# A change to a kernel

A Trainium2 kernel in raw Bass. Each change is traced through the code before it is run; then its result is given, and at the end why.

## The inputs

From the reference program:

~~~python
kernel_name = 'mk_vit_tower_d1_tok_img1024_r4_3bfeac'
~~~

The reference program's inputs, by name, type and shape:

~~~text
x: float32 [16, 4, 128, 256]
L0_tok_w1: float32 [32, 128]
L0_tok_b1: float32 [32]
L0_tok_w2: float32 [512, 32]
L0_tok_b2: float32 [512]
L0_attn_W_qkv: float32 [768, 256]
L0_attn_b_qkv: float32 [768]
L0_attn_W_o: float32 [256, 256]
L0_attn_b_o: float32 [256]
L0_ffn_gate_w: float32 [64, 256]
L0_ffn_gate_bias: float32 [64]
L0_ffn_eg_w: float32 [64, 128, 256]
L0_ffn_eu_w: float32 [64, 128, 256]
L0_ffn_ed_w: float32 [64, 256, 128]
L0_ffn_sg_w: float32 [256, 256]
L0_ffn_su_w: float32 [256, 256]
L0_ffn_sd_w: float32 [256, 256]
~~~

## The kernel

This version passes the check below. Parts that the changes do not touch are left out, as marked.

~~~python
import concourse.bass as bass
from concourse import mybir
from contextlib import ExitStack
F32 = mybir.dt.float32
BF16 = mybir.dt.bfloat16
I32 = mybir.dt.int32
ALU = mybir.AluOpType
ACT = mybir.ActivationFunctionType
AX = mybir.AxisListType.X
SP, PE, POOL = mybir.EngineType.SP, mybir.EngineType.PE, mybir.EngineType.Pool
SCALAR, VECTOR = mybir.EngineType.Activation, mybir.EngineType.DVE
P = 128
NB = 16
NG = 4
D = 256
KT = D // P
TOKENS = NB * P
HID = 32
HEADS, HD = 16, 16
GH = 4
NGRP = HEADS // GH
E, INTER, TOPK = 64, 128, 6
# ... lines 23 to 43 left out
C_AT = {}
# ... lines 45 to 52 left out
def build(nc, x, w1t, b1, w2t, b2, wqkv, bqkv, wo, bo, gate, gbias, sgu, sd, wexp, const, out):
# ... lines 54 to 56 left out
    with ExitStack() as ctx:
# ... lines 58 to 64 left out
        def c(name, rows=P):
            at, n = C_AT[name]
            return const_sb[0:rows, at:at + n]
# ... lines 68 to 73 left out
        w1_sb = sb("w1_sb", [P, HID])
        b1_sb = sb("b1_sb", [HID, 1])
        w2_sb = sb("w2_sb", [HID, NG, P])
        b2_sb = sb("b2_sb", [P, NG])
        wqkv_sb = sb("wqkv_sb", [P, KT, 3 * D])
        bqkv_sb = sb("bqkv_sb", [P, 6])
        bv_wide = sb("bv_wide", [P, KT, P])
        wo_sb = sb("wo_sb", [P, KT, D])
        bo_sb = sb("bo_sb", [P, D])
        gate_sb = sb("gate_sb", [P, KT, E])
        gbias_sb = sb("gbias_sb", [P, E])
        gbias_half = sb("gbias_half", [P, E])
        sgu_sb = sb("sgu_sb", [P, KT, 2 * D])
        sd_sb = sb("sd_sb", [P, KT, D])
        x_sb = sb("x_sb", [P, NB, NG, D])
        xsum = sb("xsum", [P, NB])
        gel = sb("gel", [HID, 5, NB])
        wtok = sb("wtok", [P, NB, NG])
        wsm = sb("wsm", [P, 3, NB])
        wexpd = sb("wexpd", [P, NB, NG])
        wshift = sb("wshift", [P, NB, NG])
        h_all = sb("h_all", [P, NB, D])
# ... lines 96 to 101 left out
        xnt = sb("xnt", [P, 2, KT, P])
        qt = sb("qt", [P, 2, 2, P])
        kpair = sb("kpair", [P, 2, 2, 2, P])
        bq_small = sb("bq_small", [P, 2])
        bk_half = sb("bk_half", [P, 2, 2])
        vaug = sb("vaug", [P, 2, HEADS, 2 * HD])
# ... lines 108 to 113 left out
        ont = sb("ont", [P, KT, P])
# ... lines 115 to 153 left out
        def row_of(img):
            n = img % NROW
            return row[:, n, :, :] if n < NROW - 2 else early_rows[:, n - NROW + 2, :, :]
        spare = wring[:].rearrange("p r n -> p (r n)")
        junk = spare[:, 0:NG * D]
        flat = x_sb[:].rearrange("p b g d -> p (b g d)")
        x2t_all = x_sb[:].rearrange("p b g d -> p (b g) d")
        at = NB * D
        sth = flat[:, at:at + 2 * 2 * D].rearrange("p (m n) -> p m n", m=2)
        at += 2 * 2 * D
        sht = flat[:, at:at + 4 * 2 * D].rearrange("p (t m n) -> p t m n", t=2, m=2)
        at += 4 * 2 * D
        fin_sb = flat[:, at:at + NFIN * TOPK * D].rearrange("p (i k n) -> p i k n", k=TOPK, n=D)
        xt = prob[:, :, 0:KT, :]
        silu, hm, ht = probt[:, :, 0, :], probt[:, :, 1, :], probt[:, :, 2, :]
        ps = [psum(f"ps{i}") for i in range(8)]
        psQ, psO, psA, psX, psC = ps[0:4], ps[4], ps[5], ps[6], ps[7]
# ... lines 171 to 173 left out
        def S(name):
            if name not in s:
                s[name] = sem(name)
            return s[name]
        weights_in = {name: S(f"{name}_in") for name in ("w1", "b1", "w2", "b2", "wqkv", "bqkv", "wo", "bo", "gbias",
# ... lines 179 to 181 left out
        for name in ("consts_ready", "sum_act", "sum_dve", "tok_chain", "tok_hid", "tok_tanh",
                     "tok_h", "bv_spread", "bv_projected", "bias_joined", "tok_w", "tok_shift", "tok_exp",
                     "mix_chain", "ln1_done", "xn_transposed", "xnt_ready", "qk_done", "q_ready", "k_ready",
                     "qk_bias", "v_done", "v_ready", "scores_done", "nmax_ready", "exp_done",
                     "prob_transposed", "probt_ready", "pv_done", "ot_ready", "ot_turned", "c2_chain", "o_ready",
                     "o_transposed", "ont_ready", "bias_added", "proj_done", "ln_chain", "x2_ready", "var_ready", "root_ready", "var_eps", "half_set",
# ... lines 188 to 199 left out
        stored = S("stored")
        fin_in = [S(f"fin_in{j}") for j in range(NFIN)]
        block = ctx.enter_context(nc.Block())
# ... lines 203 to 211 stand in the diff
        def tile_loop(eng, engine, step, first, drain):
            for t in range(first, U):
                step(0, t, t, False)
# ... lines 215 to 222 left out
        def loaded(src, engine, most):
            why = "the table's making bounds it for any counts"
            _, vals = nc.values_load_multi_w_load_instructions(src, engines=[engine], min_val=0, max_val=max(most),
                                                               skip_runtime_bounds_check_because=why)
            return [nc.s_assert_within(v, 0, m, skip_runtime_bounds_check_because=why)
# ... lines 228 to 241 stand in the diff
            sp.dma_start(bo_sb[:], bo.to_broadcast([P, D])).then_inc(weights_in["bo"], 16)
            for j in range(1, 4):
                sp.dma_start(x_sb[:, 4 * j:4 * j + 4, :, :].rearrange("p b g d -> p (b g) d"),
                             x[4 * j:4 * j + 4].rearrange("b g c d -> c (b g) d")).then_inc(x_in[3 + j], 16)
            sp.dma_start(gbias_sb[:], gbias.to_broadcast([P, E])).then_inc(weights_in["gbias"], 16)
            sp.dma_start(gate_sb[:], gate).then_inc(weights_in["gate"], 16)
            sp.dma_start(sgu_sb[:], sgu).then_inc(weights_in["sgu"], 16)
            sp.dma_start(sd_sb[:], sd).then_inc(weights_in["sd"], 16)
            sp.wait_ge(S("pads_ready"), 1)
            sp.dma_start(slots_dram[0:SLOTS, :].rearrange("(e r) n -> r e n", e=E)[0:P],
                         pads[:, 0:1, :].to_broadcast([P, E, ROW])).then_inc(padded, 16)
            for k in range(0, DEAD, NY):
                sp.dma_start(slots_dram[SLOTS + k * P:SLOTS + (k + NY) * P, :].rearrange("(a r) n -> r a n", a=NY),
                             pads[:, 1:1 + NY, :]).then_inc(padded, 16)
            sp.wait_ge(padded, 16 + 16 * (DEAD // NY))
            for n in range(NROW):
                sp.wait_ge(scattered[n], 16 * TOPK * NB // NROW)
            sp.wait_ge(S("tab_ready"), TABLES)
            def load_tile(i, q, t, tail):
                u, uq = t + 1, (q + 1) % U
                at, slot, ex, fresh = loaded(tab_i[0:1, ds(u, 1), :].rearrange("p a b -> p (a b)"), SP,
                                             (SLOTS + (DEAD - 1) * P, RING - 1, E - 1, 1))
                wait(sp, S("down_done"), u - RING + 1)
                sp.dma_start(wring[:, ds(slot, 1), :], wexp[ds(ex, 1)].rearrange("a p d -> p a d"),
                             cond=fresh).then_inc(w_in[uq], 16)
                wait(sp, y_out[uq % NY], 16 * (U // NY * (i + (q + 1) // U - 1) + uq // NY + 1))
                sp.dma_start(xring[:, uq, :], slots_dram[ds(at, P), :]).then_inc(xt_in[uq], 16)
            last = tile_loop(sp, SP, load_tile, -1, 0)
            sp.wait_ge(xt_in[0], 16 * last + 32)
            sp.wait_ge(w_in[0], 16 * last + 32)
            for a in range(NY):
                sp.wait_ge(y_out[a], 16 * (U // NY) * last + 16 * (U // NY))
            for b in range(NB):
                wait(sp, S("fin_ready"), b - NFIN + 1)
                sp.dma_start(fin_sb[:, b % NFIN, :, :].rearrange("p k d -> p (k d)"),
# ... lines 277 to 279 left out
        def _(pool):
# ... lines 281 to 285 left out
            def roots(lo, hi, n):
                nc.gpsimd.tensor_scalar(rv[:, lo:hi], mv[:, lo:hi, 1], EPS, None, ALU.add).then_inc(S("var_eps"), 1)
                pool.wait_ge(S("var_eps"), n)
                nc.gpsimd.tensor_tensor(rs[:, lo:hi], rv[:, lo:hi], minus_half[:, lo:hi], ALU.pow).then_inc(
# ... lines 290 to 297 stand in the diff
                def scatter(choices):
                    for k in choices:
                        nc.gpsimd.indirect_dma_start(
# ... lines 301 to 303 left out
                if has(v):
                    pool.wait_ge(S("ln1_done"), v + 1)
                    nc.gpsimd.tensor_tensor(h_all[:, v, :], h_all[:, v, :], bo_sb[:], ALU.add).then_inc(
# ... lines 307 to 313 stand in the diff
                    scatter(range(TOPK))
            image_loop(pool, step, -2, NB + 2)
            pool.wait_ge(S("tab_ready"), TABLES)
# ... lines 317 to 329 left out
        def _(act):
            summed = [0]
            def sum_image(b):
                act.wait_ge(x_in[min(b, 3 + b // 4)], 16)
                if summed[0]:
                    act.wait_ge(S("sum_act"), summed[0])
                summed[0] += 1
                nc.scalar.activation(junk, x_sb[:, b, :, :].rearrange("p g d -> p (g d)"), ACT.Identity,
                                     accum_out=xsum[:, b:b + 1]).then_inc(S("sum_act"), 1)
            def mixing_tanh(part):
                lo, hi = PARTS[part]
                act.wait_ge(S("tok_hid"), 2 * part + 1)
                nc.scalar.activation(gel[:, 3, lo:hi], gel[:, 2, lo:hi], ACT.Tanh, scale=0.7978845608028654).then_inc(
                    S("tok_tanh"), 1)
            def mixing_exp(part):
# ... lines 345 to 355 stand in the diff
                    wait(act, S("sh_chain"), 2 * (j - 1) + m + 1)
# ... lines 357 to 367 stand in the diff
                    wait(act, S("prob_transposed"), n - 1)
                    for j in range(GH):
                        last = nc.scalar.activation(prob[:, sp, j, :], psQ[g][:, j * P:(j + 1) * P], ACT.Exp,
                                                    bias=nmax[:, g, j:j + 1])
                    last.then_inc(S("exp_done"), 1)
                def turn(g):
                    n, sp = NGRP * b + g, g % 2
                    act.wait_ge(S("prob_transposed"), n + 1)
                    wait(act, S("pv_done"), n - 1)
                    nc.scalar.copy(probt[:, sp].rearrange("p a k -> p (a k)"), psQ[g][:]).then_inc(
                        S("probt_ready"), 1)
                def keys(m):
                    for half in range(2):
                        last = nc.scalar.activation(kpair[:, par, m, half, :], psA[:, (2 + m) * P:(3 + m) * P],
                                                    ACT.Identity, bias=bk_half[:, m, half:half + 1],
                                                    scale=c("half")[:, half:half + 1])
                    last.then_inc(S("k_ready"), 1)
                def queries(m):
                    nc.scalar.activation(qt[:, par, m, :], psA[:, m * P:(m + 1) * P], ACT.Identity,
                                         bias=bq_small[:, m:m + 1], scale=HD ** -0.5).then_inc(S("q_ready"), 1)
# ... lines 388 to 390 left out
                if has(v):
                    act.wait_ge(S("v_done"), v + 1)
                    wait(act, S("pv_done"), NGRP * (v - 1))
                    nc.scalar.copy(vaug[:, q, :, 0:HD], psA[:, 0:D].rearrange("p (h d) -> p h d", d=HD)).then_inc(
                        S("v_ready"), 1)
# ... lines 396 to 404 stand in the diff
                if has(cc):
                    act.wait_ge(S("o_transposed"), cc + 1)
                    wait(act, S("proj_done"), cc)
                    nc.scalar.copy(ont[:].rearrange("p a k -> p (a k)"), psC[:, 0:D]).then_inc(S("ont_ready"), 1)
                if has(a):
                    act.wait_ge(S("xn_transposed"), a + 1)
# ... lines 411 to 416 stand in the diff
                    nc.scalar.activation(gth[:], psX[:, 0:E], ACT.Tanh, scale=0.5).then_inc(S("gate_tanh"), 1)
                if has(b):
                    turn(2)
# ... lines 420 to 423 left out
                if has(a):
                    if b == -2:
                        act.wait_ge(S("qk_bias"), 2)
# ... lines 427 to 430 left out
                    for m in range(2):
                        queries(m)
                if has(b):
# ... lines 434 to 441 stand in the diff
            shared_tanh(1)
            act.wait_ge(S("tab_ready"), TABLES)
            nc.scalar.activation(silu[:, 0, :], silu[:, 1, :], ACT.Silu)
# ... lines 445 to 466 left out
            for b in range(NB):
                act.wait_ge(S("fin_ready"), b + 1)
                act.dma_start(out[b * P:(b + 1) * P, :], h_all[:, b, :]).then_inc(stored, 16)
            act.wait_ge(stored, 16 * NB)
        @block.vector
        def _(dve):
# ... lines 473 to 485 left out
            nc.vector.memset(vaug[:, :, :, HD + 1:], 0.0)
# ... lines 487 to 489 left out
            nc.vector.memset(vaug[:, :, :, HD:HD + 1], 1.0)
            def sum_image(b):
                dve.wait_ge(x_in[min(b, 3 + b // 4)], 16)
                nc.vector.reduce_sum(xsum[:, b:b + 1], x_sb[:, b, :, :].rearrange("p g d -> p (g d)"),
                                     axis=AX).then_inc(S("sum_dve"), 1)
            def lk(ins):
# ... lines 496 to 506 stand in the diff
                if part == 0:
                    dve.wait_ge(const_in, 16)
                    nc.vector.tensor_copy(ident_b[:], ident)
                    for k in range(GH):
                        nc.vector.tensor_copy(causal_b[:, k, :], c("causal"))
                    nc.vector.tensor_copy(before_b[:], c("before"))
                    nc.vector.tensor_copy(upto_b[:], c("upto", E)).then_inc(S("consts_ready"), 1)
            def gelu(part):
                lo, hi = PARTS[part]
                g = [gel[:, k, lo:hi] for k in range(5)]
# ... lines 517 to 543 stand in the diff
            def mix(a, g):
                hb = image(h_all, a)
                xg = x_sb[:, ds(a, 1), g, :].rearrange("p a d -> p (a d)")
                wg = wtok[:, ds(a, 1), g:g + 1].rearrange("p a d -> p (a d)")
                if g == 0:
                    dve.sem_clear(S("mix_chain"))
                    nc.vector.tensor_scalar(hb, xg, wg, None, ALU.mult).then_inc(S("mix_chain"), 1)
                    return
                dve.wait_ge(S("mix_chain"), g)
                nc.vector.scalar_tensor_tensor(out=hb, in0=xg, scalar=wg, in1=hb, op0=ALU.mult,
                                               op1=ALU.add).then_inc(S("mix_chain"), 1)
            def apply(src, dst, which):
                return nc.vector.tensor_scalar(dst, src, mv[:, which, 0:1], rs[:, which:which + 1],
                                               ALU.subtract, ALU.mult)
# ... lines 558 to 561 left out
            o3 = psX[:].rearrange("p (h d) -> p h d", d=2 * HD)
            def den_of(cc):
                dve.wait_ge(S("ot_turned"), cc + 1)
                nc.vector.reciprocal(rden[:], o3[:, :, HD:HD + 1].rearrange("p h o -> p (h o)")).then_inc(
                    S("c2_chain"), 1)
            def normalise(cc):
                dve.wait_ge(S("c2_chain"), cc + 1)
                wait(dve, S("o_transposed"), cc)
                nc.vector.tensor_tensor(o_sb[:].rearrange("p (h d) -> p h d", d=HD), o3[:, :, 0:HD],
                                        rden[:].unsqueeze(2).to_broadcast([P, HEADS, HD]), ALU.mult).then_inc(
                    S("o_ready"), 1)
            ROUTE = 12
            def route(d, q, k):
                if k == 0:
                    dve.sem_clear(S("g_chain"))
                    dve.wait_ge(S("gate_tanh"), d + 1)
                    nc.vector.scalar_tensor_tensor(out=score[:], in0=gth[:], scalar=0.5, in1=gbias_half[:],
                                                   op0=ALU.mult, op1=ALU.add).then_inc(S("score_read"), 1)
# ... lines 580 to 596 left out
                elif k == 5:
                    done(nc.vector.tensor_tensor(mk[:, 0:E].rearrange("p (g e) -> p g e", g=EG),
                                                 score[:].rearrange("p (g e) -> p g e", g=EG),
                                                 gsel[:].unsqueeze(2).to_broadcast([P, EG, EG]), ALU.mult))
# ... lines 601 to 608 left out
                elif k == 9:
                    done(nc.vector.tensor_scalar(tsum[:], tsum[:], 1e-8, None, ALU.add))
                elif k == 10:
                    done(nc.vector.reciprocal(tinv[:, q:q + 1], tsum[:]))
                elif k == 11:
                    at = C_AT["dest"][0]
                    done(nc.vector.tensor_copy(
                        row_of(d)[:, :, TO_AT:TO_AT + 1].rearrange("p k o -> p (k o)").bitcast(I32),
                        const_sb[:, ds(at + TOPK * d, TOPK)].bitcast(I32)))
                elif k == ROUTE:
                    pass
            def place(d, q, k):
                if k == 0:
                    dve.sem_clear(S("d_chain"))
                    dve.wait_ge(S("pos_done"), d + 1)
                    nc.vector.tensor_tensor(key0[:], psC[:, 0:E], c("ebase"), ALU.add).then_inc(S("key_read"), 1)
                    nc.vector.tensor_tensor(selsum[:, 0:E], selsum[:, 0:E], sel_b[:, q, :], ALU.add).then_inc(
                        S("d_chain"), 1)
                elif k == 1:
                    dve.wait_ge(S("key_read"), d + 1)
                    nc.vector.tensor_tensor(key[:], key0[:], sel_b[:, q, :], ALU.mult).then_inc(S("d_chain"), 1)
# ... lines 630 to 635 left out
                elif k == 4:
                    nc.vector.tensor_tensor(wjunk[:], key[:].unsqueeze(1).to_broadcast([P, TOPK, E]),
                                            key8[:, 0:TOPK].unsqueeze(2).to_broadcast([P, TOPK, E]),
                                            ALU.is_equal).then_inc(S("d_chain"), 1)
                elif k == 5:
                    dve.wait_ge(S("d_chain"), 4)
                    nc.vector.tensor_tensor(wjunk[:], wjunk[:], masked[:, q, 0:E].unsqueeze(1).to_broadcast([P, TOPK, E]),
                                            ALU.mult).then_inc(S("d_chain"), 1)
# ... lines 644 to 646 left out
                elif k == 7:
                    dve.wait_ge(S("d_chain"), 6)
                    nc.vector.tensor_scalar(row_of(d)[:, :, W_AT:W_AT + 1].rearrange("p k o -> p (k o)"), wraw[:],
                                            tinv[:, q:q + 1], None, ALU.mult).then_inc(S("row_ready"), 1)
            def shared_gate(j):
                for m in range(2):
                    dve.wait_ge(S("gu_tanh"), 2 * j + m + 1)
                    nc.vector.scalar_tensor_tensor(out=sth[:, m, :], in0=sth[:, m, :], scalar=1.0, in1=psG[m][:],
                                                   op0=ALU.add, op1=ALU.mult).then_inc(S("sh_mul"), 1)
            def shared_mul(j):
                for m in range(2):
# ... lines 658 to 660 left out
                    nc.vector.scalar_tensor_tensor(out=sht[:, j % 2, m, :], in0=sth[:, m, :], scalar=0.5,
                                                   in1=psU[m][:], op0=ALU.mult, op1=ALU.mult).then_inc(
                        S("sh_chain"), 1)
            def shared_out(j):
                for n in range(4):
                    hb = h_all[:, 4 * j + n, :]
                    dve.wait_ge(S("shared_done"), 4 * j + n + 1)
# ... lines 668 to 675 stand in the diff
                    nmax_of(b, 2)
                    nmax_of(b, 3)
                if has(a):
# ... lines 679 to 681 left out
                if has(a):
                    mix(a, 1)
                if has(cc):
# ... lines 685 to 690 stand in the diff
                    place(e, q, 1)
                if has(a):
                    mix(a, 3)
# ... lines 694 to 703 stand in the diff
                    ins.then_inc(S("ln_chain"), 1)
                    ln[0] += 1
                if has(d):
                    route(d, par, 0)
                if hi > lo:
                    dve.sem_clear(S("ln_chain"))
                if has(d):
                    route(d, par, 1)
                if has(a):
                    dve.wait_ge(S("mix_chain"), NG)
# ... lines 714 to 720 left out
                if has(cc):
                    dve.wait_ge(S("proj_done"), cc + 1)
                    dve.wait_ge(S("bias_added"), cc + 1)
                    norm_step(nc.vector.tensor_tensor(image(h_all, cc), image(h_all, cc), psC[:, D:2 * D], ALU.add))
                if has(d):
                    route(d, par, 5)
                if has(cc):
                    dve.wait_ge(S("ln_chain"), ln[0])
# ... lines 729 to 731 left out
                at = ln[0]
                for w in range(lo, hi):
                    dve.wait_ge(S("ln_chain"), at)
                    nc.vector.bn_aggr(mv[:, w, :], st[:, w, :]).then_inc(S("var_ready"), 1)
                for k in range(ROUTE - 6):
# ... lines 737 to 774 stand in the diff
            image_loop(dve, step, -1, NB + 2)
            tn = [0]
            def lt(ins):
                link(ins, "t_chain", 0, tn)
            dve.wait_ge(S("t_count"), 1)
            nc.vector.tensor_copy(n_f[:], psX[0:E, 0:1])
            nc.vector.tensor_copy(n_first[:], psX[0:1, E:E + 1])
            lt(nc.vector.tensor_scalar(cnt_i[:, 0:1], psX[0:E, 0:1], float(P - 1), None, ALU.add))
# ... lines 783 to 785 left out
            nc.vector.tensor_tensor(nt_f[:, 3:4], psX[0:E, 1:2], n_f[:], ALU.subtract)
            nc.vector.tensor_copy(nt_b[:], nt_f[:, 1:2]).then_inc(S("t_rows"), 1)
            dve.wait_ge(S("t_cum"), 1)
            lt(nc.vector.tensor_copy(cum[:], psX[0:E, 0:1]))
            nc.vector.tensor_scalar(past[:], c("tile", E), cum[:, 0:1], None, ALU.is_ge).then_inc(S("t_rows"), 1)
            dve.wait_ge(S("t_past"), 1)
            ex, before, rank = (psX[0:1, k * NTAB:(k + 1) * NTAB] for k in range(3))
            lt(nc.vector.tensor_tensor(tab[:, 1, :], c("tile", 1), before, ALU.subtract))
            lt(nc.vector.tensor_scalar(tab[:, 1, :], tab[:, 1, :], float(P), None, ALU.mult))
            lt(nc.vector.scalar_tensor_tensor(out=tab[:, 4, :], in0=psC[0:1, 0:NTAB], scalar=n_first[:, 0:1],
                                              in1=tab[:, 1, :], op0=ALU.add, op1=ALU.subtract))
            lt(nc.vector.scalar_tensor_tensor(out=tab[:, 2, :], in0=ex, scalar=float(REGION), in1=tab[:, 4, :],
                                              op0=ALU.mult, op1=ALU.add))
# ... lines 799 to 807 left out
            lt(nc.vector.tensor_scalar(live[:], psX[0:1, 0:NTAB:U][:, 0:TURNS + 1], float(E), None, ALU.is_lt))
            lt(nc.vector.reduce_sum(live[:, 0:1], live[:, 0:TURNS], axis=AX))
            nc.vector.tensor_scalar(last_turn[:], live[:, 0:1], -1.0, None, ALU.add).then_inc(S("tab_ready"), 1)
# ... lines 811 to 814 left out
            def tile_step(i, q, t, tail):
                if not tail:
# ... lines 817 to 819 left out
                    nc.vector.tensor_tensor(hm[:, q % 2, :], silu[:, q % 2, :], psS[q % 2][:, INTER:2 * INTER],
                                            ALU.mult).then_inc(S("h_ready"), 1)
                v, a = t - 2, (q - 2) % NY
                if has(v, 0, NT):
# ... lines 824 to 826 left out
                    nc.vector.tensor_scalar(y[:, a, :], ps[6 + q % 2][:, 0:D],
                                            xring[:, (q - 2) % U, W_AT:W_AT + 1], None,
                                            ALU.mult).then_inc(S("y_ready"), 1)
            tile_loop(dve, VECTOR, tile_step, 0, 2)
            def late_mul(j):
                for m in range(2):
# ... lines 833 to 835 left out
                    nc.vector.tensor_tensor(sht[:, j % 2, m, :], sth[:, m, :], psU[m][:], ALU.mult).then_inc(
                        S("sh_chain"), 1)
            late_mul(2)
            for b in range(NB + 2):
                if b == 5:
                    late_mul(3)
                if b < NB:
                    f = fin_sb[:, b % NFIN, :, :]
                    dve.wait_ge(fin_in[b % NFIN], 16 * (b // NFIN) + 16)
                    nc.vector.tensor_tensor(f[:, 0:3, :], f[:, 0:3, :], f[:, 3:6, :], ALU.add).then_inc(
                        S("fin_half"), 1)
                if b >= 2:
                    f = fin_sb[:, (b - 2) % NFIN, :, :]
                    dve.wait_ge(S("fin_pair"), 2 * (b - 2) + 2)
                    nc.vector.tensor_tensor(h_all[:, b - 2, :], f[:, 0, :], f[:, 2, :], ALU.add).then_inc(
                        S("fin_ready"), 1)
                if 1 <= b <= NB:
                    f = fin_sb[:, (b - 1) % NFIN, :, :]
                    dve.wait_ge(S("fin_half"), b)
                    nc.vector.tensor_tensor(f[:, 0, :], f[:, 0, :], f[:, 1, :], ALU.add).then_inc(S("fin_pair"), 1)
                    if b - 1 < NB // 2:
# ... lines 857 to 861 left out
                    nc.vector.tensor_tensor(f[:, 2, :], f[:, 2, :], rest, ALU.add).then_inc(S("fin_pair"), 1)
        @block.tensor
        def _(pe):
            def mm(*a, **k):
                return nc.tensor.matmul(*a, **k)
            def both(dst, lhs, rhs):
                for k in range(KT):
                    last = mm(dst, lhs(k), rhs(k), start=k == 0, stop=k == KT - 1)
# ... lines 870 to 883 stand in the diff
                    last = mm(at[:, g * n:(g + 1) * n], w2_sb[:, g, :], gel[:, 4, lo:hi], start=True, stop=True)
# ... lines 885 to 894 stand in the diff
                    if m < 2:
                        pe.wait_ge(S("sh_mul"), 2 * (j - 1) + m + 1)
                    else:
# ... lines 898 to 900 left out
                both((psG + psU)[m][:], lambda k: sgu_sb[:, k, m * P:(m + 1) * P],
                     lambda k: x4[:, :, k * P:(k + 1) * P]).then_inc(S("gu_done"), 1)
            def shared_down(j):
                pe.wait_ge(S("sh_chain"), 2 * j + 2)
                for n in range(4):
                    wait(pe, S("h2_ready"), 4 * j + n - 1)
                    both(psD[n % 2][:, 0:D], lambda k: sht[:, j % 2, k, n * P:(n + 1) * P],
                         lambda k: sd_sb[:, k, :]).then_inc(S("shared_done"), 1)
            FIRST_CHUNK = {(NB, 1): 0, (NB, 3): 1, (NB + 1, 1): 2, (NB + 1, 2): 3, (NB + 2, 1): 4}
            def shared_between(b, k):
                part = FIRST_CHUNK.get((b, k)) if isinstance(b, int) else None
                if part == 4:
                    shared_down(0)
                elif part is not None:
                    shared_up(0, part)
            def step(b, par):
                a, v, cc, d, e, q = b + 2, b + 1, b - 1, b - 2, b - 3, 1 - par
                if isinstance(b, int) and b == 0:
                    for name in ("gate", "sgu", "sd"):
                        pe.wait_ge(weights_in[name], 16)
                def scores(img, pair, p):
                    if pair == 0:
                        pe.wait_ge(S("k_ready"), 2 * img + 2)
                        pe.wait_ge(S("q_ready"), 2 * img + 2)
                    for i in range(2):
                        wait(pe, S("probt_ready"), NGRP * (img - 1) + 2 * pair + 1 + i)
                        mm(psQ[2 * pair + i][:], ident_b[:], causal_b[:].rearrange("p a k -> p (a k)"), start=True,
                           stop=False)
                    for m in range(2):
                        for i in range(2):
                            at = 32 * (2 * pair + i)
                            last = mm(psQ[2 * pair + i][:, m * 2 * P:(m + 1) * 2 * P], qt[at:at + 32, p, m, :],
                                      kpair[at:at + 32, p, m, :, :].rearrange("p a k -> p (a k)"),
# ... lines 934 to 936 left out
                def turn(g):
                    n, sp = NGRP * b + g, g % 2
                    pe.wait_ge(S("exp_done"), n + 1)
                    for j in range(GH):
                        last = nc.tensor.transpose(psQ[g][:, j * P:(j + 1) * P], prob[:, sp, j, :], ident)
                    last.then_inc(S("prob_transposed"), 1)
                def pv(g):
                    n, sp = NGRP * b + g, g % 2
# ... lines 945 to 948 left out
                    for j in range(GH):
                        last = mm(psO[32 * j:32 * j + 32, g * P:(g + 1) * P], vaug[:, par, 2 * g + j % 2 + 8 * (j // 2), :],
                                  probt[:, sp, j, :], start=True, stop=True)
                    last.then_inc(S("pv_done"), 1)
                def two(dst, src, done):
                    for k in range(KT):
                        last = nc.tensor.transpose(dst[:, k * P:(k + 1) * P], src[:, k * P:(k + 1) * P], ident)
                    last.then_inc(S(done), 1)
                def project():
                    for m in (2, 3, 0, 1):
                        last = both(psA[:, m * P:(m + 1) * P], lambda k: wqkv_sb[:, k, m * P:(m + 1) * P],
# ... lines 960 to 965 left out
                if has(cc):
                    pe.wait_ge(S("ot_ready"), cc + 1)
                    wait(pe, S("gate_tanh"), cc - 1)
                    for g in range(NGRP):
                        last = nc.tensor.transpose(psX[:, g * P:(g + 1) * P], ot_sb[:, g, :], ident)
                    last.then_inc(S("ot_turned"), 1)
                if has(v):
                    pe.wait_ge(S("q_ready"), 2 * v + 2)
# ... lines 974 to 979 stand in the diff
                if has(b):
                    pv(0)
                shared_between(b, 0)
                if has(d):
                    pe.wait_ge(S("x2_ready"), d + 1)
                    wait(pe, S("o_ready"), min(cc + 1, NB))
                    two(psX, row_of(d)[:, 0, :], "x2_transposed")
                if has(b):
                    pv(1)
# ... lines 989 to 1002 stand in the diff
                    pe.wait_ge(S("x2t_ready"), d + 1)
                    both(psX[:, 0:E], lambda k: x2t_all[:, d, k * P:(k + 1) * P], lambda k: gate_sb[:, k, :]).then_inc(
                        S("gate_done"), 1)
                if has(b):
                    turn(2)
                if has(cc):
                    pe.wait_ge(S("ont_ready"), cc + 1)
                    wait(pe, S("x2_ready"), cc)
                    both(psC[:, D:2 * D], lambda k: ont[:, k, :], lambda k: wo_sb[:, k, :]).then_inc(
# ... lines 1012 to 1018 left out
                    pv(2)
                shared_between(b, 2)
# ... lines 1021 to 1028 stand in the diff
            mm(psX[0:E, 1:2], selsum[:, 1:E + 1], ones_b[:, 0:1], start=True, stop=True)
            mm(psX[0:1, E:2 * E], ones_b[:, 0:1], selsum[:, 0:E], start=True, stop=True).then_inc(S("t_count"), 1)
            shared_up(1, 0)
            pe.wait_ge(S("t_rows"), 1)
            mm(psX[0:E, 0:1], upto_b[:], nt_b[:], start=True, stop=True).then_inc(S("t_cum"), 1)
            shared_up(1, 1)
            pe.wait_ge(S("t_rows"), 2)
            for k in range(3):
                mm(psX[0:1, k * NTAB:(k + 1) * NTAB], nt_f[:, k:k + 1], past[:], start=True, stop=True)
            mm(psC[0:1, 0:NTAB], nt_f[:, 3:4], past[:], start=True, stop=True).then_inc(S("t_past"), 1)
# ... lines 1039 to 1044 left out
            def tile_step(i, q, t, tail):
                u = t + 1
                if not tail:
# ... lines 1048 to 1050 left out
                    for k in range(KT):
# ... lines 1052 to 1061 left out
                if has(t, 0, NT) and not tail:
# ... lines 1063 to 1065 left out
                    both(psS[q % 2][:, 0:2 * INTER], lambda k: xt[:, q % 2, k, :],
# ... lines 1067 to 1077 left out
                if has(v, 0, NT):
# ... lines 1079 to 1081 left out
                    mm(ps[6 + vq][:, 0:D], ht[:, vq, :], wring[:, ds(slots[q - 2], 1), KT * 2 * INTER:WCOLS],
# ... lines 1083 to 1086 left out
            def late_up(j, m):
# ... lines 1088 to 1092 left out
                both((psG + psU)[m][:], lambda k: sgu_sb[:, k, m * P:(m + 1) * P],
                     lambda k: x2t_all[:, 4 * j:4 * j + 4, k * P:(k + 1) * P]).then_inc(S("gu_done"), 1)
            def late_down(j):
                pe.wait_ge(S("sh_chain"), 2 * j + 2)
                for n in range(4):
# ... lines 1098 to 1100 left out
                    mm(psL[b % 4][:, 0:D], ident, h_all[:, b, :], start=True, stop=False)
                    for k in range(KT):
                        last = mm(psL[b % 4][:, 0:D], sht[:, j % 2, k, n * P:(n + 1) * P], sd_sb[:, k, :],
                                  start=False, stop=k == KT - 1)
# ... lines 1105 to 1113 left out
_ARGS = ("x", "w1t", "b1", "w2t", "b2", "wqkv", "bqkv", "wo", "bo", "gate", "gbias", "sgu", "sd", "wexp",
         "const")
def kernel(x, L0_tok_w1, L0_tok_b1, L0_tok_w2, L0_tok_b2, L0_attn_W_qkv, L0_attn_b_qkv, L0_attn_W_o, L0_attn_b_o,
# ... lines 1117 to 1121 left out
    def rows(w):
        w = np.asarray(w)
        return np.ascontiguousarray(w.T.reshape(KT, P, w.shape[0]).transpose(1, 0, 2))
    const = np.zeros((P, C_COLS), np.float32)
    def put(name, v):
        at, n = C_AT[name]
        const[:, at:at + n] = v
# ... lines 1129 to 1132 left out
    put("half", p[:, None] // HD % 2 == np.arange(2)[None, :])
    put("ebase", np.arange(E)[None, :] * REGION + P + 1)
    at = (np.arange(NB)[None, :, None] * P + p[:, None, None]) * TOPK + np.arange(TOPK)
# ... lines 1136 to 1138 left out
    put("dest", at.astype(np.int32).reshape(P, NB * TOPK).view(np.float32))
# ... lines 1140 to 1142 left out
    up = np.stack([eg, eu], 1).reshape(E, 2 * INTER, KT, P).transpose(0, 3, 2, 1).reshape(E, P, KT * 2 * INTER)
# ... lines 1144 to 1146 left out
    order = (head[:, None] * HD + np.arange(HD)).reshape(-1)
    bqkv = np.asarray(L0_attn_b_qkv)
    bqkv = np.concatenate([bqkv[0:2 * D], bqkv[2 * D:][order]])
    arrays = dict(
        x=np.asarray(x), w1t=np.ascontiguousarray(np.asarray(L0_tok_w1).T), b1=np.asarray(L0_tok_b1)[:, None],
        w2t=np.ascontiguousarray(np.asarray(L0_tok_w2).reshape(P, NG, HID).transpose(2, 1, 0)),
        b2=np.asarray(L0_tok_b2).reshape(P, NG), wqkv=rows(L0_attn_W_qkv),
        bqkv=np.ascontiguousarray(bqkv.reshape(6, P).T), wo=rows(np.asarray(L0_attn_W_o)[:, order]),
# ... lines 1155 to 1165 left out
~~~

## The check

Each version is built for the chip and then run in the instruction-level simulator with its race detector on. The run must end, and the outputs must be finite and agree with the reference within bounds. A version can fail by a data race, a semaphore race, a deadlock, NaN or inf, wrong values, a read of memory that it has not written, or a refusal by the build. The simulator fills memory that was never written with NaN and refuses most reads of bytes that still belong to an earlier tile. The race detector takes semaphore waits and drains, with what follows from them, as order. Queue order serves between TensorE's matmuls and transposes, except in the row-tile case below; on another engine it does not order a compute instruction's write after an earlier compute instruction's read, whatever the distance. It also counts as data races, when nothing orders them, two engines on one PSUM bank and 32-partition quadrant, reads included; two matmuls from different row tiles of one tiling mode into one bank and quadrant; and two Pool instructions in which different Q7 cores both read or both write the same 16 partitions, the cores being counted from each operand's start partition. A wait on an engine's compute instruction covers its earlier compute instructions. Most reads of SBUF or PSUM bytes last written under another tensor's name are refused, padding included.

## Change 1, to the kernel above

~~~diff
--- before.py
+++ after.py
@@ -203,9 +203,14 @@
         def image_loop(eng, step, first, last):
             for b in range(first, last + 1):
                 step(b, b % 2)
-        PARTS = ((0, 4), (4, NB))
-        ACT_SUMS = {-3: (0, 2), -2: (4, 5), -1: (6, 7, 8), 0: (9, 10, 12, 14)}
-        DVE_SUMS = {-3: (1, 3), 0: (11, 13, 15)}
+        PARTS = ((0, 1), (1, 4), (4, 8), (8, 12), (12, NB))
+        PART_AT = {0: 2, 3: 3, 7: 4}
+        ACT_SUMS = {-3: (0, 1, 2), -1: (4, 5), 0: (8,), 1: (9,), 2: (10, 11), 3: (12,), 4: (13,), 5: (14,), 6: (15,)}
+        DVE_SUMS = {-3: (3,), -1: (6, 7)}
+        def part_at(part):
+            bank, col = ((psA, 0), (psX, 0), (psC, 0), (psC, E), (psC, E))[part]
+            n = PARTS[part][1] - PARTS[part][0]
+            return bank[0:HID, col:col + n], bank[:, col:col + NG * n]
         TABLES = 4
         def has(b, lo=0, hi=NB - 1):
             return not isinstance(b, int) or lo <= b <= hi
@@ -228,14 +233,17 @@
                     for v, m in zip(vals, most)]
         @block.sync
         def _(sp):
-            for j in range(4):
+            def load_image(j):
                 sp.dma_start(x_sb[:, j, :, :], x[j].rearrange("g c d -> c g d")).then_inc(x_in[j], 16)
-                if j == 0:
-                    sp.dma_start(w1_sb[:], w1t).then_inc(weights_in["w1"], 16)
-                    sp.dma_start(b1_sb[:], b1).then_inc(weights_in["b1"], 16)
+            load_image(0)
+            sp.dma_start(w1_sb[:], w1t).then_inc(weights_in["w1"], 16)
+            sp.dma_start(b1_sb[:], b1).then_inc(weights_in["b1"], 16)
             sp.dma_start(w2_sb[:], w2t).then_inc(weights_in["w2"], 16)
             sp.dma_start(b2_sb[:], b2).then_inc(weights_in["b2"], 16)
+            load_image(1)
             sp.dma_start(const_sb[:], const).then_inc(const_in, 16)
+            load_image(2)
+            load_image(3)
             sp.dma_start(wqkv_sb[:], wqkv).then_inc(weights_in["wqkv"], 16)
             sp.dma_start(bqkv_sb[:], bqkv).then_inc(weights_in["bqkv"], 16)
             sp.dma_start(wo_sb[:], wo).then_inc(weights_in["wo"], 16)
@@ -290,8 +298,9 @@
                     S("root_ready"), 1)
             nc.gpsimd.memset(minus_half[:], -0.5).then_inc(S("half_set"), 1)
             pool.wait_ge(S("half_set"), 1)
-            pool.wait_ge(S("var_ready"), 2)
-            roots(0, 2, 1)
+            for n in range(2):
+                pool.wait_ge(S("var_ready"), n + 1)
+                roots(n, n + 1, n + 1)
             pool.wait_ge(S("bias_joined"), 1)
             def step(b, par):
                 v, e = b + 1, b - 3
@@ -307,7 +316,7 @@
                         S("bias_added"), 1)
                 if -2 < b <= NB:
                     pool.wait_ge(S("var_ready"), b + 4 if b < 0 else 2 * b + 4 if b <= 12 else b + 16)
-                    roots(0 if has(b + 3) else 1, 2 if has(b - 1) else 1, b + 3)
+                    roots(0 if has(b + 3) else 1, 2 if has(b - 1) else 1, b + 4)
                 if has(e):
                     pool.wait_ge(S("row_ready"), e + 1)
                     pool.sem_inc(S("pool_step"), 1)
@@ -345,11 +354,11 @@
                 lo, hi = PARTS[part]
                 act.wait_ge(S("tok_shift"), part + 1)
                 nc.scalar.activation(wexpd[:, lo:hi, :], wshift[:, lo:hi, :], ACT.Exp).then_inc(S("tok_exp"), 1)
-            for img in ACT_SUMS[-3]:
-                sum_image(img)
+            sum_image(0)
             mixing_tanh(0)
+            sum_image(1)
             mixing_exp(0)
-            act.wait_ge(weights_in["bqkv"], 16)
+            sum_image(2)
             def shared_tanh(j):
                 for m in range(2):
                     act.wait_ge(S("gu_done"), 4 * j + m + 1)
@@ -357,11 +366,8 @@
                     nc.scalar.activation(sth[:, m, :], psG[m][:], ACT.Tanh, scale=0.5).then_inc(S("gu_tanh"), 1)
             def step(b, par):
                 a, v, cc, d, q = b + 2, b + 1, b - 1, b - 2, 1 - par
-                if isinstance(b, int) and b in ACT_SUMS:
-                    for img in ACT_SUMS[b][0:3 if b else 2]:
-                        sum_image(img)
-                if isinstance(b, int) and b == 1:
-                    mixing_exp(1)
+                if b == 1:
+                    mixing_exp(2)
                 def exp(img, g):
                     n, sp = NGRP * img + g, g % 2
                     act.wait_ge(S("nmax_ready"), n + 1)
@@ -396,9 +402,10 @@
                 if has(b):
                     exp(b, 2)
                     exp(b, 3)
-                if isinstance(b, int) and b == 0:
-                    for img in ACT_SUMS[0][2:]:
-                        sum_image(img)
+                for img in ACT_SUMS.get(b, ()):
+                    sum_image(img)
+                if b > 1 and b - 1 in PART_AT:
+                    mixing_exp(PART_AT[b - 1])
                 if has(d):
                     act.wait_ge(S("x2_transposed"), d + 1)
                     nc.scalar.copy(x2t_all[:, d, :], psX[:, 0:D]).then_inc(S("x2t_ready"), 1)
@@ -411,6 +418,9 @@
                     wait(act, S("v_done"), a - 1)
                     nc.scalar.copy(xnt[:, par].rearrange("p a k -> p (a k)"), psA[:, 0:D]).then_inc(
                         S("xnt_ready"), 1)
+                if b == -2:
+                    mixing_tanh(1)
+                    mixing_exp(1)
                 if has(d):
                     act.wait_ge(S("gate_done"), d + 1)
                     wait(act, S("score_read"), d)
@@ -434,8 +444,8 @@
                     act.wait_ge(S("pv_done"), NGRP * (b + 1))
                     wait(act, S("ot_turned"), b)
                     nc.scalar.copy(ot_sb[:].rearrange("p a k -> p (a k)"), psO[:]).then_inc(S("ot_ready"), 1)
-                if isinstance(b, int) and b == 0:
-                    mixing_tanh(1)
+                if b in PART_AT:
+                    mixing_tanh(PART_AT[b])
                 if isinstance(b, int) and b == NB + 1:
                     shared_tanh(0)
             image_loop(act, step, -2, NB + 1)
@@ -496,11 +506,11 @@
                 link(ins, "tok_chain", 0, tok)
             def hidden(part):
                 lo, hi = PARTS[part]
-                n, at = hi - lo, psC if part else psA
+                at = part_at(part)[0]
                 dve.wait_ge(weights_in["b1"], 16)
                 dve.wait_ge(S("tok_h"), part + 1)
                 g = [gel[:, k, lo:hi] for k in range(5)]
-                lk(nc.vector.tensor_scalar(g[0], at[0:HID, 0:n], 1.0 / D, b1_sb[:, 0:1], ALU.mult, ALU.add))
+                lk(nc.vector.tensor_scalar(g[0], at, 1.0 / D, b1_sb[:, 0:1], ALU.mult, ALU.add))
                 lk(nc.vector.tensor_tensor(g[1], g[0], g[0], ALU.mult))
                 lk(nc.vector.tensor_scalar(g[1], g[1], 0.044715, 1.0, ALU.mult, ALU.add))
                 nc.vector.tensor_tensor(g[2], g[0], g[1], ALU.mult).then_inc(S("tok_hid"), 1)
@@ -517,27 +527,29 @@
                 dve.wait_ge(S("tok_tanh"), part + 1)
                 nc.vector.scalar_tensor_tensor(out=g[4], in0=g[3], scalar=1.0, in1=g[0],
                                                op0=ALU.add, op1=ALU.mult).then_inc(S("tok_hid"), 1)
-            def weights(part):
+            def shift(part):
                 lo, hi = PARTS[part]
-                n, at = hi - lo, psC if part else psA
+                n, at = hi - lo, part_at(part)[1]
                 dve.wait_ge(S("tok_w"), part + 1)
                 dve.wait_ge(weights_in["b2"], 16)
                 lk(nc.vector.scalar_tensor_tensor(
-                    out=wtok[:, lo:hi, :], in0=at[:, 0:NG * n].rearrange("p (g b) -> p b g", g=NG), scalar=0.5,
+                    out=wtok[:, lo:hi, :], in0=at.rearrange("p (g b) -> p b g", g=NG), scalar=0.5,
                     in1=b2_sb[:].unsqueeze(1).to_broadcast([P, n, NG]), op0=ALU.mult, op1=ALU.add))
                 lk(nc.vector.tensor_reduce(wsm[:, 0, lo:hi], wtok[:, lo:hi, :], axis=AX, op=ALU.max))
                 nc.vector.tensor_tensor(wshift[:, lo:hi, :], wtok[:, lo:hi, :],
                                         wsm[:, 0, lo:hi].unsqueeze(2).to_broadcast([P, n, NG]),
                                         ALU.subtract).then_inc(S("tok_shift"), 1)
+            def weights(part):
+                lo, hi = PARTS[part]
+                n = hi - lo
                 dve.wait_ge(S("tok_exp"), part + 1)
                 lk(nc.vector.tensor_reduce(wsm[:, 1, lo:hi], wexpd[:, lo:hi, :], axis=AX, op=ALU.add))
                 lk(nc.vector.reciprocal(wsm[:, 2, lo:hi], wsm[:, 1, lo:hi]))
                 lk(nc.vector.tensor_tensor(wtok[:, lo:hi, :], wexpd[:, lo:hi, :],
                                            wsm[:, 2, lo:hi].unsqueeze(2).to_broadcast([P, n, NG]), ALU.mult))
-            for img in DVE_SUMS[-3]:
-                sum_image(img)
             hidden(0)
             gelu(0)
+            shift(0)
             weights(0)
             def image(t, img):
                 return t[:, ds(img, 1), :].rearrange("p a d -> p (a d)")
@@ -668,8 +680,9 @@
                     nc.vector.tensor_tensor(hb, hb, psD[n % 2][:, 0:D], ALU.add).then_inc(S("h2_ready"), 1)
             def step(b, par):
                 a, v, cc, d, e, q = b + 3, b + 1, b - 1, b - 2, b - 3, 1 - par
-                if isinstance(b, int) and b == 1:
-                    weights(1)
+                if b == 1:
+                    shift(2)
+                    weights(2)
                     dve.wait_ge(weights_in["gbias"], 16)
                     lk(nc.vector.tensor_scalar(gbias_half[:], gbias_sb[:], 0.5, None, ALU.add))
                 if has(b):
@@ -685,6 +698,10 @@
                     normalise(cc)
                 if has(e):
                     place(e, q, 0)
+                    if b in PART_AT:
+                        hidden(PART_AT[b])
+                    if b - 1 in PART_AT:
+                        shift(PART_AT[b - 1])
                 if has(a):
                     mix(a, 2)
                 if has(e):
@@ -694,10 +711,11 @@
                 if has(e):
                     for k in range(2, 8):
                         place(e, q, k)
-                if isinstance(b, int) and b == 0:
-                    for img in DVE_SUMS[0]:
+                if b == -1:
+                    for img in DVE_SUMS[-1]:
                         sum_image(img)
-                    hidden(1)
+                if b == 0:
+                    hidden(2)
                 lo, hi = 0 if has(a) else 1, 2 if has(cc) else 1
                 ln = [0]
                 def norm_step(ins):
@@ -737,38 +755,49 @@
                     if has(d):
                         route(d, par, k + 7)
                 if has(a):
-                    dve.wait_ge(S("root_ready"), b + 3)
+                    dve.wait_ge(S("root_ready"), b + 4)
                     wait(dve, S("xn_transposed"), a - 1)
                     apply(image(h_all, a), xn[:, q, :], 0).then_inc(S("ln1_done"), 1)
                 if has(cc):
-                    dve.wait_ge(S("root_ready"), b + 3)
+                    dve.wait_ge(S("root_ready"), b + 4)
                     wait(dve, scattered[cc % NROW], 16 * TOPK * (cc // NROW))
                     apply(image(h_all, cc).unsqueeze(1).to_broadcast([P, TOPK, D]), row_of(cc)[:, :, 0:D], 1).then_inc(S("x2_ready"), 1)
-                if isinstance(b, int) and b == 0:
-                    gelu(1)
+                if b in PART_AT:
+                    gelu(PART_AT[b])
+                if b > 1 and b - 1 in PART_AT:
+                    weights(PART_AT[b - 1])
                 if isinstance(b, int) and b == NB + 1:
                     shared_gate(0)
                     shared_mul(0)
                 if isinstance(b, int) and b == NB + 2:
                     shared_out(0)
-            dve.wait_ge(weights_in["bqkv"], 16)
-            nc.vector.tensor_scalar(bq_small[:], bqkv_sb[:, 0:2], HD ** -0.5, None, ALU.mult).then_inc(S("qk_bias"), 1)
-            nc.vector.tensor_tensor(bk_half[:], bqkv_sb[:, 2:4].unsqueeze(2).to_broadcast([P, 2, 2]),
-                                    c("half").unsqueeze(1).to_broadcast([P, 2, 2]), ALU.mult).then_inc(S("qk_bias"), 1)
-            nc.vector.tensor_copy(bv_wide[:], bqkv_sb[:, 4:6].unsqueeze(2).to_broadcast([P, KT, P])).then_inc(
-                S("bv_spread"), 1)
-            for n in range(2):
+            def first_norm(n):
                 mix(n, 0)
                 for g in range(1, NG):
                     mix(n, g)
                 dve.wait_ge(S("mix_chain"), NG)
                 nc.vector.bn_stats(st[:, n, :], image(h_all, n)).then_inc(S("ln_chain"), 1)
-            for n in range(2):
-                dve.wait_ge(S("ln_chain"), 2)
+                dve.wait_ge(S("ln_chain"), n + 1)
                 nc.vector.bn_aggr(mv[:, n, :], st[:, n, :]).then_inc(S("var_ready"), 1)
-            dve.wait_ge(S("root_ready"), 1)
-            for n in range(2):
+            def first_apply(n):
+                dve.wait_ge(S("root_ready"), n + 1)
                 apply(image(h_all, n), xn[:, n, :], n).then_inc(S("ln1_done"), 1)
+            first_norm(0)
+            for img in DVE_SUMS[-3]:
+                sum_image(img)
+            first_apply(0)
+            hidden(1)
+            dve.wait_ge(weights_in["bqkv"], 16)
+            nc.vector.tensor_scalar(bq_small[:], bqkv_sb[:, 0:2], HD ** -0.5, None, ALU.mult).then_inc(S("qk_bias"), 1)
+            nc.vector.tensor_tensor(bk_half[:], bqkv_sb[:, 2:4].unsqueeze(2).to_broadcast([P, 2, 2]),
+                                    c("half").unsqueeze(1).to_broadcast([P, 2, 2]), ALU.mult).then_inc(S("qk_bias"), 1)
+            gelu(1)
+            nc.vector.tensor_copy(bv_wide[:], bqkv_sb[:, 4:6].unsqueeze(2).to_broadcast([P, KT, P])).then_inc(
+                S("bv_spread"), 1)
+            shift(1)
+            weights(1)
+            first_norm(1)
+            first_apply(1)
             dve.wait_ge(weights_in["bo"], 16)
             dve.wait_ge(S("bv_projected"), 1)
             nc.vector.tensor_tensor(bo_sb[:], bo_sb[:], psC[:, 0:D], ALU.add).then_inc(S("bias_joined"), 1)
@@ -870,14 +899,14 @@
                 return last
             def mixing_in(part):
                 lo, hi = PARTS[part]
-                n, at = hi - lo, psC if part else psA
+                at = part_at(part)[0]
                 pe.wait_ge(weights_in["w1"], 16)
                 for name, sums in (("sum_act", ACT_SUMS), ("sum_dve", DVE_SUMS)):
                     pe.wait_ge(S(name), sum(img < hi for part_of in sums.values() for img in part_of))
-                mm(at[0:HID, 0:n], w1_sb[:], xsum[:, lo:hi], start=True, stop=True).then_inc(S("tok_h"), 1)
+                mm(at, w1_sb[:], xsum[:, lo:hi], start=True, stop=True).then_inc(S("tok_h"), 1)
             def mixing_out(part):
                 lo, hi = PARTS[part]
-                n, at = hi - lo, psC if part else psA
+                n, at = hi - lo, part_at(part)[1]
                 pe.wait_ge(weights_in["w2"], 16)
                 pe.wait_ge(S("tok_hid"), 2 * part + 2)
                 for g in range(NG):
@@ -885,10 +914,7 @@
                 last.then_inc(S("tok_w"), 1)
             mixing_in(0)
             mixing_out(0)
-            pe.wait_ge(S("bv_spread"), 1)
-            pe.wait_ge(weights_in["wo"], 16)
-            both(psC[:, 0:D], lambda k: bv_wide[:, k, :], lambda k: wo_sb[:, k, :]).then_inc(S("bv_projected"), 1)
-            pe.wait_ge(weights_in["wqkv"], 16)
+            mixing_in(1)
             pe.wait_ge(S("consts_ready"), 1)
             def shared_up(j, m):
                 if j:
@@ -974,6 +1000,10 @@
                     both(psA[:, 0:D], lambda k: xnt[:, q, k, :], lambda k: wqkv_sb[:, k, 2 * D:3 * D]).then_inc(
                         S("v_done"), 1)
                 if has(e):
+                    if b in PART_AT:
+                        mixing_in(PART_AT[b])
+                    if b - 1 in PART_AT:
+                        mixing_out(PART_AT[b - 1])
                     pe.wait_ge(S("sel_ready"), e + 1)
                     mm(psC[:, 0:E], before_b[:], sel_b[:, q, :], start=True, stop=False)
                     mm(psC[:, 0:E], ones_b[:], selsum[:, 0:E], start=False, stop=True).then_inc(S("pos_done"), 1)
@@ -989,14 +1019,21 @@
                 if has(cc):
                     pe.wait_ge(S("o_ready"), cc + 1)
                     wait(pe, S("key_read"), e + 1)
+                    if has(e) and b in PART_AT:
+                        pe.wait_ge(S("tok_hid"), 2 * PART_AT[b] + 1)
+                    if has(e) and b - 1 in PART_AT:
+                        pe.wait_ge(S("tok_shift"), PART_AT[b - 1] + 1)
                     two(psC, o_sb, "o_transposed")
                 if has(a):
                     pe.wait_ge(S("ln1_done"), a + 1)
                     wait(pe, S("v_ready"), a)
                     two(psA, xn[:, par, :], "xn_transposed")
                 shared_between(b, 1)
-                if isinstance(b, int) and b == 0:
-                    mixing_in(1)
+                if b == -2:
+                    mixing_out(1)
+                    pe.wait_ge(weights_in["wqkv"], 16)
+                if b == 0:
+                    mixing_in(2)
                 if has(v):
                     scores(v, 0, q)
                 if has(d):
@@ -1021,8 +1058,13 @@
                 if has(b):
                     pv(3)
                 shared_between(b, 3)
-                if isinstance(b, int) and b == 0:
-                    mixing_out(1)
+                if b == -2:
+                    pe.wait_ge(S("bv_spread"), 1)
+                    pe.wait_ge(weights_in["wo"], 16)
+                    both(psC[:, 0:D], lambda k: bv_wide[:, k, :], lambda k: wo_sb[:, k, :]).then_inc(
+                        S("bv_projected"), 1)
+                if b == 0:
+                    mixing_out(2)
             image_loop(pe, step, -2, NB + 2)
             pe.wait_ge(S("row_ready"), NB)
             mm(psX[0:E, 0:1], selsum[:, 0:E], ones_b[:, 0:1], start=True, stop=True)
~~~

### Trace

1. Hunks in order.
- `PARTS` grows to five parts. `part_at` gives psA, psX, psC col 0, psC col 64 twice. `PART_AT` = {0:2, 3:3, 7:4}. The sum tables are new.
- SP: loads reordered, same semaphores.
- Pool: two prologue `roots`; the loop's `roots` count becomes b+4.
- ACT prologue: sums 0, 1, 2 around tanh(0) and exp(0); the `bqkv` wait is removed.
- ACT step: sums move behind `exp(b, 3)`; exp(2) at b=1, exp(3) at b=4, exp(4) at b=8; tanh(1) and exp(1) at b=-2; tanh(2,3,4) at b=0,3,7.
- DVE: `weights` split into `shift` and `weights`; hidden and shift placed after `place(e,q,0)`; `root_ready` b+4; prologue interleaved per image.
- PE: `mixing_in(1)` in the prologue; the bv projection into psC[:,0:256] and the `wqkv` wait move into step -2; parts 3 and 4 go before the position matmuls; two new waits precede `two(psC, ...)`.

2. Sum counts. ACT sums in the order 0,1,2,4,5,8,...,15; DVE sums 3,6,7. The `mixing_in` waits (act, dve) are: hi=1 (1,0); hi=4 (3,1); hi=8 (5,3); hi=12 (9,3); hi=16 (13,3). Each count is a prefix of its engine's order. ACT issues 4,5 at b=-1, 8..11 by b=2, and 12..15 by b=6, ahead of PE's b=0, 3 and 7. All 16 images are covered once.

3. `root_ready` and `var_eps`. The prologue passes n=1, 2; loop b=-1 passes 3, b=0 passes 4. DVE waits b+4, so 3 at b=-1. `var_ready` is 1, 2 after the two `first_norm`, then 3 at b=-1 as Pool expects. `roots(1,2,2)` touches column 1, and `first_apply(0)` reads column 0. The counts agree.

4. Prologue progress. PE: in(0), out(0), in(1), `consts_ready` (from hidden(0)). In step -2: `ln1_done`≥1, transpose to psA, out(1), which needs `tok_hid`≥4.
DVE: first_apply(0), hidden(1) (`tok_h` 2, available once `sum_act` is 3 and `sum_dve` is 1), `qk_bias`, gelu(1), which needs `tok_tanh` 2.
ACT step -2: the xnt copy (`xn_transposed` 1), tanh(1) (`tok_hid` 3), exp(1) (`tok_shift` 2). shift(1) needs `tok_w` 2 from out(1), which follows the transpose directly. ACT's keys and queries come after exp(1), and PE reaches out(1) without them. The bv projection ends PE step -2, and DVE waits for it only after first_apply(1). No cycle forms.
The removed ACT `bqkv` wait is covered by `act.wait_ge(S("qk_bias"), 2)`.

5. `sem_clear(S("mix_chain"))` in first_norm(1). Are the four increments of image 0 ordered before it? `dve.wait_ge(S("mix_chain"), NG)` in first_norm(0) comes earlier on the same engine, so they are. `ln_chain` reaches 1, then 2, each waited for before the clear in step -1. mix(0,0) reads `wtok` after the `lk` chain of weights(0); the body of `link` is left out.

6. psX for part 1. in(1) writes psX[0:32,0:3]; hidden(1) reads it after `tok_h` 2; out(1) writes psX[:,0:12] after `tok_hid` 4; shift(1) reads after `tok_w` 2. The next PE write to psX is at b=1 (cc=0). It follows the `ln1_done`≥2 wait of b=-1, and first_apply(1) comes after shift(1) on DVE.
psA for part 0: the transpose waits `ln1_done` 1, which follows shift(0). Both banks are ordered.

7. psC early. The bv projection is read by DVE's `bo_sb` add after `bv_projected`. in(2) at PE b=0 follows the `ln1_done`≥3 wait, incremented in DVE step -1, after that add. hidden(2) waits `tok_h` 3, out(2) waits `tok_hid` 6, and shift(2) opens DVE b=1. PE b=1's `two(psC)` waits `o_ready` 1 from normalise(0), later than shift(2). This matches the earlier part-1 path.

8. Part 3 write, PE b=3 (e=0, cc=2, d=1). `mixing_in(3)` writes psC[0:32,64:68], waiting only on w1, `sum_act` 9 and `sum_dve` 3. Which readers of bank 7 could still be open?
- ACT's ont copy of b=2 (cc=1): PE b=2's projection waited `ont_ready` 2, so it is closed.
- DVE's `norm_step(... psC[:, D:2*D] ...)` of DVE step b=2 (cc=1). The Trainium skill, PSUM — Partial Sum Buffer, states that different columns of one bank and quadrant still collide, so this read has to be ordered before the write.
In the passing code, the first psC write of the step stands behind `pe.wait_ge(S("sel_ready"), e + 1)`. At b=3 that is selection for d=0, made in DVE step 2. ROUTE is 12; `route(d, par, 5)` and the k+7 loop come after the psC add, and the selection needs the mask of k=5 onward, so that wait closed the read. The lines incrementing `sel_ready` are left out. The new `mixing_in` is placed before that wait.

9. Does another PE wait cover that read? Earlier waits in PE b=3 are on `ot_ready`, `gate_tanh` and `q_ready`, plus lines left out. These printed ones are ACT increments.
- DVE waits in PE b=2: `x2_ready` d+1=1 (DVE step 1); `o_ready` 2 (early DVE step 2, before the add); `ln1_done` a+1=5, image 4, which DVE (a=b+3) makes in step 1; `x2_ready` cc=1. None reaches the add.
- Transitively through ACT: PE b=3 waits `q_ready` 2v+2=10, queries of image 4, in ACT step 2. Before those, ACT waited `nmax_ready` for exp(2,3) (top of DVE step 2).
- ACT lines 420 to 430 are left out. They fall after `turn(2)`, and PE issues `scores(v,0,q)` for image 3 in step 2. `exp(img, g)` takes an image argument, so exp(v,0..1) is likely there, waiting `nmax_ready` 13 or 14.
- Where DVE step 2 calls nmax_of(v,0..1) is not printed. The visible order runs `route 1`, `mix_chain` wait, lines 714 to 720 left out, then the psC add. After the add the printed lines, with the diff, run to the end of the step, apart from 729 to 731. Those three lines sit under `if has(cc)` after an `ln_chain` wait. The nmax calls therefore come before the add, and the chain through ACT does not cover it.
- `sum_act` 9 is image 11, in ACT step 2 right after exp(2,3), which is earlier still.
- `ot_ready` 3 is the end of ACT step 2 and adds only PE waits (`pv_done`, `ot_turned`).
- Lines 960 to 965 open PE b=3, probably with `turn(0)` waiting `exp_done` 13, the same chain.
On the printed lines, nothing orders the matmul into psC quadrant 0 after DVE's read of psC[:,256:512].

10. The same gap returns at b=4: `mixing_out(3)` waits `tok_hid` 8 from gelu(3) at the end of DVE step 3, after that step's add, so that write is closed. At b=7, in(4) has the gap of step 9 again, and out(4) at b=8 is closed.

11. Remaining places.
- `start=True` of the position matmul clears bits, not data, so columns 64..79 survive until they are read.
- hidden(3) follows place(0,q,0), which waited `pos_done`, so PE is off the bank. `two(psC)` waits `tok_hid` 7 at b=3 and 9 at b=7, and `tok_shift` 4 and 5, matching the counts.
- weights(3) ends DVE b=4, before mix(8) at b=5; weights(4) ends b=8, before mix(12) at b=9.
- Deadlock: exp(3) in ACT b=4 needs shift(3), after normalise(3) and `pos_done`; those need only ACT step 3 and early step 4. Progress holds.
- The new operands are fp32 PSUM slices from partition 0, legal for PE and DVE.

12. Weighing. Counts, progress and values hold. The fault is `mixing_in(3)` writing bank psC ahead of the `sel_ready` wait, unordered against DVE's residual add reading that bank in step 2, with the same gap for `mixing_in(4)` at b=7. A detector that works from semaphore order would report it on any schedule, unless a left-out wait at the head of the PE step covers it. The forecast is a data race, a PSUM bank conflict.

Verdict before the run: it fails with a data race (chance of passing: 27 in 100).

### Result

The version failed with a data race.

~~~text
PsumBankConflict: PSUM bank conflict (core 0): PE WRITE(ps7) and the earlier DVE READ(ps7) both use PSUM bank 7, partitions 0-31, and nothing orders them: the earlier instruction is DVE instruction #126 and engine PE is only synchronized with DVE instructions through #125.
Prior Instruction I-3337 : DVE TensorTensor wait:S[bias_added]>=2 out=[dt.float32@h_all_set+256:[[4096, 128], [1, 256]]] in=[dt.float32@h_all_set+256:[[4096, 128], [1, 256]], dt.float32@ps7_set+256:[[512, 128], [1, 256]]] op=AluOpType.add  update:S[ln_chain]++1
Current Instruction I-5395 :  PE Matmult wait:S[sum_dve]>=3 out=[dt.float32@ps7_set+64:[[512, 32], [1, 4]]] in=[dt.float32@xsum_set+8:[[16, 128], [1, 4]], dt.float32@w1_sb_set:[[32, 128], [1, 32]]] start_tensor_calc=True stop_tensor_calc=True tile_size=(128, 32) tile_position=(0, 0)  update:S[tok_h]++1
~~~

## Trying a fix

Step 8 found this fault and step 9 ruled out other cover: the matmul of `mixing_in(3)` into `ps7` column 64 waits `sum_dve` 3, while DVE #126 is the residual add; PE knows DVE only through #125. All mixing matmuls there belong behind `sel_ready`, covering b=7 too.

~~~diff
--- before.py
+++ after.py
@@ -1001,9 +1001,9 @@
                         S("v_done"), 1)
                 if has(e):
+                    pe.wait_ge(S("sel_ready"), e + 1)
                     if b in PART_AT:
                         mixing_in(PART_AT[b])
                     if b - 1 in PART_AT:
                         mixing_out(PART_AT[b - 1])
-                    pe.wait_ge(S("sel_ready"), e + 1)
                     mm(psC[:, 0:E], before_b[:], sel_b[:, q, :], start=True, stop=False)
                     mm(psC[:, 0:E], ones_b[:], selsum[:, 0:E], start=False, stop=True).then_inc(S("pos_done"), 1)
~~~

The `sel_ready` wait already protected the first psC write of this step in the passing kernel, and selection e comes from DVE step b-1, after its residual add. It needs nothing from the mixing part of step b, so no cycle forms, and no count changes. The remaining risk is a later fault hidden by this one, such as an order in left-out lines around `wring` or the `tok_chain` links. Chance of passing: 83 in 100.

The patched version passed the check.

The pass confirms that order behind `sel_ready` cures the reported race; the patched version was not run on a chip. The forecast's "after its residual add" rests on left-out lines, though the pass supports it. The same move covers `mixing_in(4)` at b=7. It gives up any start of the mixing matmuls before the routing is done; `mixing_out` did not need it, its `tok_hid` wait already following the previous step's add.

## Why change 1 failed

Two engines that touch one PSUM bank in the same 32-partition quadrant have to be ordered, even when their columns are disjoint. The check states this, and the Trainium skill, PSUM — Partial Sum Buffer, agrees. Before the change, the step's first printed psC write stood behind the `sel_ready` wait, whose increment stands on left-out lines; the passing repair, which only moves this wait, shows that it follows the previous step's add. On a chip such an overlap raises `PSUM_COLLISION` and can corrupt the read; whether the two overlap in time there is not run.

The trace in hindsight. Steps 8 and 9 decided it, and their conclusion holds. Three statements on the way do not stand as written. Step 9 says that ACT lines 420 to 430 are left out, while 424 to 426 are printed. It also places the unprinted lines 729 to 731 all under `if has(cc)`, though `route(d, par, 6)` probably stands there. Step 10 says that the gap returns at b=4 and then itself shows that write closed, so of the two later places it names, only b=7 repeats it.

Step 8 rested on left-out lines for the `sel_ready` increment; the passing repair supports it. Step 9 guessed where `nmax_of(v, ...)` and `exp(v, ...)` stand and what opens the PE step. The message settles that no unseen wait covers the add. Step 5 leaned on the unprinted `link`.

Step 10's second gap, `mixing_in(4)` at b=7, was not reported, as the run stopped earlier. The patched version lacks it, since the moved wait precedes that write too.

To carry over. When a matmul is inserted into spare columns of a shared PSUM bank, check whether it lands above the wait that ordered the step's first write to that bank after the previous step's readers; disjoint columns in one bank and quadrant give no protection.
